# A change to a kernel

A Trainium2 kernel in Tile for eight cores. Each change is traced through the code before it is run; then its result is given, and at the end why.

## The inputs

From the reference program:

~~~python
kernel_name = 'mk_adj_resnorm_d1_adj_r2_b74223'
_drawn_inputs = setup_float32
def setup_float32(seed: int=0):
    np.random.seed(seed)
    _w = jnp.asarray
    def _rec_inputs():
        import jax
        import jax.numpy as jnp
        _gk = jax.random.key(0)
        x = -0.000125 + 0.9999 * jax.random.normal(jax.random.fold_in(_gk, 1), (16, 512, 512), jnp.float32)
        _a = jax.random.bernoulli(jax.random.fold_in(_gk, 2), 0.0078125, (16, 512, 512))
        _a = jnp.logical_or(_a, jnp.swapaxes(_a, -1, -2))
        _a = jnp.logical_or(_a, jnp.eye(512, dtype=bool))
        _af = _a.astype(jnp.float32)
        _af = _af * jax.random.uniform(jax.random.fold_in(_gk, 3), (16, 512, 512), jnp.float32, 0.05, 0.999994)
        adj = _af
        return (x, adj)
    x, adj = _rec_inputs()
    def _L0_gnn_setup():
        import jax, jax.numpy as jnp
        import numpy as np
        B, N, H, E = (64, 256, 512, 4)
        BN_EPS = 1e-05
        key = jax.random.key(0)
        ks = jax.random.split(key, 6)
        x = jax.random.normal(ks[0], (B, N, H), dtype=jnp.float32)
        adj = jax.random.uniform(ks[1], (B, N, N), dtype=jnp.float32)
        stdv = 1.0 / np.sqrt(H)
        expert_w = jax.random.uniform(ks[2], (E, H, H), minval=-stdv, maxval=stdv, dtype=jnp.float32)
        r_std = 1.0 / np.sqrt(H)
        router_w = jax.random.uniform(ks[3], (H, E), minval=-r_std, maxval=r_std, dtype=jnp.float32)
        router_b = jax.random.uniform(ks[4], (E,), minval=-r_std, maxval=r_std, dtype=jnp.float32)
        bn_gamma = jnp.ones((E, H), dtype=jnp.float32)
        bn_beta = jnp.zeros((E, H), dtype=jnp.float32)
        return {'x': x, 'adj': adj, 'router_w': router_w, 'router_b': router_b, 'expert_w': expert_w, 'bn_gamma': bn_gamma, 'bn_beta': bn_beta}
    _L0_gnn_all = _L0_gnn_setup()
    _L0_gnn_in = {k: v for k, v in _L0_gnn_all.items() if k in ('router_w', 'router_b', 'expert_w', 'bn_gamma', 'bn_beta')}
    del _L0_gnn_all
    return {'x': x, 'adj': adj, 'L0_gnn_router_w': _L0_gnn_in['router_w'], 'L0_gnn_router_b': _L0_gnn_in['router_b'], 'L0_gnn_expert_w': _L0_gnn_in['expert_w'], 'L0_gnn_bn_gamma': _L0_gnn_in['bn_gamma'], 'L0_gnn_bn_beta': _L0_gnn_in['bn_beta']}
def setup_float32(seed=0):
    import zlib
    import numpy as np
    out = dict(_drawn_inputs(seed))
    spreads = {'L0_gnn_bn_gamma': (1.0, 0.2), 'L0_gnn_bn_beta': (0.0, 0.1)}
    factors = {}
    for name, (base, spread) in spreads.items():
        noise = np.random.default_rng([zlib.crc32(name.encode()), seed]).standard_normal(out[name].shape)
        drawn = base * np.exp(spread * noise) if base else spread * noise
        out[name] = jnp.asarray(drawn.astype(out[name].dtype))
    for name, factor in factors.items():
        out[name] = (out[name] * factor).astype(out[name].dtype)
    return out
def setup_inputs():
    return {k: jnp.asarray(v).astype(jnp.bfloat16) for k, v in setup_float32(0).items()}
~~~

## The kernel

This version passes the check below.

~~~python
import contextlib
import numpy as np
from concourse import bass, mybir
from concourse.libnrt import PhysicalAddress, get_dma_mask_from_physical, logical_to_physical_core_id
BF = mybir.dt.bfloat16
F32 = mybir.dt.float32
U32 = mybir.dt.uint32
AF = mybir.ActivationFunctionType
ALU = mybir.AluOpType
AX = mybir.AxisListType
ET = mybir.EngineType
EPS = 1e-5
MSGS = [(0, 0, 1), (0, 1, 1), (0, 2, 1), (0, 3, 1), (1, 0, 2), (1, 2, 2)]
NMSG = len(MSGS)
NEAR, FAR = (1, 4, 5), (2, 3, 6, 7)
SEMS = [(0, (r,)) for r in NEAR + FAR] + [(1, NEAR)] + [(1, (r,)) for r in FAR] + [(i, g) for i in range(2, NMSG) for g in (NEAR, FAR)]
NSEM = 3 + len(SEMS)
SPLIT = ((0, 0), (0, 1))
WARM = (512, 512, 512, 256)
LAST = ((0, 192), (192, 384), (384, 512))
ROWS = 7 + len(LAST)
ACT_KC = 3
SUB_KC = (0, 1, 2)
def _sem(i, r):
    return 3 + next(k for k, (m, g) in enumerate(SEMS) if m == i and r in g)
def input_shard_spec():
    s = (("core_a", "core_b", "hbm"), None, None)
    return {"x": s, "adj": s}
def _consts():
    c = np.zeros((128, 160), np.float32)
    c[:, 0:128] = np.eye(128, dtype=np.float32)
    for p in range(128):
        row = min(p % ROWS, 7)
        for j in range(2):
            c[p, 128 + j * 4 + row % 4] = 1.0
        c[p, 144] = row // 4
        c[p, 145:149] = range(4)
    return c
def kernel(tc, ins, outs):
    nc = tc.nc
    out = outs[0]
    x_d, adj_d = ins["x"], ins["adj"]
    rw_d, rb_d = ins["L0_gnn_router_w"], ins["L0_gnn_router_b"]
    w_d, gam_d, bet_d = ins["L0_gnn_expert_w"], ins["L0_gnn_bn_gamma"], ins["L0_gnn_bn_beta"]
    cst_d = nc.inline_tensor(_consts(), name="gnn_consts")
    out_v = out.rearrange("b (p t) k -> p b t k", t=4)
    x_v = x_d.rearrange("b (p t) h -> b p t h", t=4)
    adj_v = adj_d.rearrange("b (p t) m -> b p t m", t=4)
    w_v = w_d.rearrange("e (c p) k -> p e c k", p=128)
    with contextlib.ExitStack() as es:
        sb = es.enter_context(tc.sbuf_pool(name="sb", bufs=1))
        ps_mm = es.enter_context(tc.psum_pool(name="psmm", bufs=6))
        ps_s = es.enter_context(tc.psum_pool(name="pss", bufs=2))
        def T(shape, dt, name):
            return sb.tile(shape, dt, name=name)
        adj = [T([128, 4, 512], BF, f"adj{b}") for b in range(2)]
        x = [T([128, 4, 512], BF, f"x{b}") for b in range(2)]
        adjT = [T([128, 4, 512], BF, f"adjT{b}") for b in range(2)]
        PT = [T([128, 4, 512], BF, f"PT{b}") for b in range(2)]
        W = [T([128, 4, 512], BF, f"W{b}") for b in range(2)]
        oT = [T([128, 4, 512], BF, "oT0")]
        yT = [T([128, 4, 512], BF, f"yT{b}") for b in range(2)]
        yo = [T([128, n, 512], BF, f"yo{i}") for i, (_, _, n) in enumerate(MSGS)]
        rx = [[T([128, n, 512], BF, f"rx{r}_{i}") for i, (_, _, n) in enumerate(MSGS)] for r in range(1, 8)]
        cst = T([128, 160], F32, "cst")
        ident = cst[:, 0:128]
        identb = T([128, 128], BF, "identb")
        onesb = T([128, 512], BF, "onesb")
        ones = T([128, 128], F32, "ones")
        eps = T([128, 1], F32, "eps")
        warm = T([128, 1], F32, "warm")
        rw = T([128, 4, 4], BF, "rw")
        rwf = T([128, 4, 4], F32, "rwf")
        prod = [T([128, 5, 4], F32, f"prod{b}") for b in range(2)]
        rb = T([1, 4], BF, "rb")
        gb = T([128, 2, 4, 4], BF, "gb")
        gbs = T([128, 2, 2, 4, 4], F32, "gbs")
        gbT = T([128, 2, 2, 4], F32, "gbT")
        s8 = [T([128, 8], F32, f"s8_{b}") for b in range(2)]
        mx8 = [T([128, 8], F32, f"mx8_{b}") for b in range(2)]
        idx8 = [T([128, 8], U32, f"idx8_{b}") for b in range(2)]
        idf = T([128, 2], F32, "idf")
        idd = T([ROWS, 1], F32, "idd")
        oh = T([128, 2, 4], F32, "oh")
        pts = [T([128, 4], F32, f"pts{b}") for b in range(2)]
        ptb = [T([128, 4, 2], BF, f"ptb{b}") for b in range(2)]
        st1 = T([128, ROWS], F32, "st1")
        st2 = T([128, ROWS], F32, "st2")
        pay0 = T([ROWS, 1], F32, "pay0")
        pay1 = T([ROWS, 128], F32, "pay1")
        pay2 = T([ROWS, 128], F32, "pay2")
        recv0 = T([8 * ROWS, 1], F32, "recv0")
        recv1 = T([8 * ROWS, 128], F32, "recv1")
        recv2 = T([8 * ROWS, 128], F32, "recv2")
        sel = T([8 * ROWS, 2, 4], BF, "sel")
        sels = T([8 * ROWS, 2, 4], F32, "sels")
        cnt = T([128, 2], F32, "cnt")
        rc = T([128, 2], F32, "rc")
        mean = T([128, 2, 4], F32, "mean")
        m2 = T([128, 2, 4], F32, "m2")
        rs = T([128, 2, 4], F32, "rs")
        betb = T([128, 2, 4], BF, "betb")
        nbeta = T([128, 2, 4], F32, "nbeta")
        junk = T([128, 512], BF, "junk")
        oG = [T([128, 4, 512], BF, f"oG{b}") for b in range(2)]
        nmg = T([128, 2, 4], F32, "nmg")
        shared = [recv0[:], recv1[:], recv2[:]] + [t[:] for r in rx for t in r]
        with tc.collective(replica_groups=[list(range(8))], shared_outs=shared, sems=NSEM + 1) as cc:
            with tc.manual_schedule(engines={ET.PE, ET.DVE, ET.Activation}):
                for t in range(4):
                    nc.sync.dma_start(out=adj[0][:, t:t + 1, :], in_=adj_v[0, :, t:t + 1, :])
                for s0, ns in ((0, 1), (1, 1), (2, 2)):
                    nc.sync.dma_start(out=x[0][:, s0:s0 + ns, :], in_=x_v[0, :, s0:s0 + ns, :])
                nc.sync.dma_start(out=rb[:], in_=rb_d[:].unsqueeze(0))
                nc.sync.dma_start(out=rw[:], in_=rw_d.rearrange("(c p) e -> p c e", p=128))
                nc.sync.dma_start(out=adj[1][:], in_=adj_v[1])
                nc.sync.dma_start(out=x[1][:], in_=x_v[1])
                for g, src in enumerate((gam_d, bet_d)):
                    nc.sync.dma_start(out=gb[:, g, :, :], in_=src.rearrange("e (c p) -> p e c", p=128))
                nc.gpsimd.memset(identb[:], 0.0)
                nc.gpsimd.affine_select(out=identb[:], in_=identb[:], compare_op=ALU.not_equal, fill=1.0, base=0, pattern=[[-1, 128]], channel_multiplier=1)
                nc.gpsimd.dma_start(out=cst[:], in_=cst_d[:, :])
                nc.vector.memset(onesb[:], 1.0)
                nc.vector.memset(eps[:], EPS)
                nc.vector.memset(ones[:], 1.0)
                nc.vector.memset(st1[:, 8:ROWS], 0.0)
                for b in range(2):
                    nc.vector.memset(s8[b][:], -3.0e38)
                    nc.vector.memset(prod[b][:, 4, :], 0.0)
                nc.scalar.activation(warm[:], eps[:], AF.Abs_reciprocal_sqrt)
                wps = ps_s.tile([128, 512], F32, name="wps", tag="s")
                for n in WARM:
                    nc.tensor.matmul(wps[:, 0:n], lhsT=onesb[:, 0:128], rhs=onesb[:, 0:n], start=True, stop=True)
                def transposes(b):
                    for t in range(4):
                        pt = ps_mm.tile([128, 4, 128], BF, name="pt", tag="mm")
                        for s in range(4):
                            nc.tensor.transpose(pt[:, s, :], adj[b][:, t, s:512:4], identb[:])
                        if b == 1 and t == 0:
                            route(0)
                        if t % 2 == 1:
                            nc.vector.tensor_copy(adjT[b][:, :, t * 128:(t + 1) * 128], pt[:])
                        else:
                            nc.scalar.copy(adjT[b][:, :, t * 128:(t + 1) * 128], pt[:])
                def colsum(b):
                    cs = ps_s.tile([128, 4], F32, name="cs", tag="s")
                    for hc in range(4):
                        for s in range(4):
                            nc.tensor.matmul(cs[:, hc:hc + 1], lhsT=x[b][:, s, hc * 128:(hc + 1) * 128], rhs=onesb[:, 0:1], start=(s == 0), stop=(s == 3))
                    nc.vector.tensor_tensor(prod[b][:, 0:4, :], rwf[:], cs[:].unsqueeze(2).broadcast_to([128, 4, 4]), op=ALU.mult)
                def route(b):
                    sc = ps_s.tile([128, 20], F32, name="sc", tag="s")
                    nc.tensor.matmul(sc[:], lhsT=ones[:], rhs=prod[b][:].rearrange("p c e -> p (c e)"), start=True, stop=True)
                    nc.vector.tensor_reduce(s8[b][:, 0:4], sc[:].rearrange("p (c e) -> p e c", c=5), axis=AX.X, op=ALU.add)
                    nc.vector.max(mx8[b][:], s8[b][:])
                    nc.vector.max_index(idx8[b][:], mx8[b][:], s8[b][:])
                    e = nc.sync.value_load(idx8[b][0:1, 0:1], min_val=0, max_val=3)
                    nc.sync.dma_start(out=W[b][:], in_=w_v[:, bass.ds(e, 1), :, :].rearrange("p o c k -> p (o c) k"))
                    nc.vector.tensor_copy(idf[:, b:b + 1], idx8[b][:, 0:1])
                def pmm(b, ps, hc, s):
                    nc.tensor.matmul(ps[:], lhsT=x[b][:, s, hc * 128:(hc + 1) * 128], rhs=adjT[b][:, s, :], start=(s == 0), stop=(s == 3))
                def evac_p(b, hc, ps):
                    if hc % 2 == 0:
                        nc.vector.tensor_scalar(PT[b][:, hc, :], ps[:], 1.0, 0.0, op0=ALU.mult, op1=ALU.add, accum_out=pts[b][:, hc:hc + 1])
                    else:
                        nc.scalar.activation(PT[b][:, hc, :], ps[:], AF.Identity, accum_out=pts[b][:, hc:hc + 1])
                def split_sums(b):
                    nc.vector.tensor_copy(ptb[b][:, :, 0], pts[b][:])
                    nc.vector.tensor_tensor(ptb[b][:, :, 1], pts[b][:], ptb[b][:, :, 0], op=ALU.subtract)
                def out_sums(b):
                    sm = ps_s.tile([128, 4, 2], F32, name="sm", tag="s")
                    for kc in range(4):
                        for hc in range(4):
                            nc.tensor.matmul(sm[:, kc, :], lhsT=W[b][:, hc, kc * 128:(kc + 1) * 128], rhs=ptb[b][:, hc, :], start=(hc == 0), stop=(hc == 3))
                    nc.vector.tensor_reduce(st1[:, 4 * b:4 * b + 4], sm[:], axis=AX.X, op=ALU.add)
                def square(ps, row, n0, n1):
                    nc.scalar.activation(junk[:, n0:n1], ps[:], AF.Square, accum_out=st2[:, row:row + 1])
                def omm(b, kc, n0, n1, row=None, sq=True):
                    row = 4 * b + kc if row is None else row
                    ps = ps_mm.tile([128, n1 - n0], F32, name="mm", tag="mm")
                    for hc in range(4):
                        nc.tensor.matmul(ps[:], lhsT=W[b][:, hc, kc * 128:(kc + 1) * 128], rhs=PT[b][:, hc, n0:n1], start=(hc == 0), stop=(hc == 3))
                    if sq:
                        square(ps, row, n0, n1)
                    return ps
                def centred(b, kc, n0, n1, src, eng=None):
                    (eng or nc.vector).tensor_scalar(oG[b][:, kc, n0:n1], src[:], mean[:, b, kc:kc + 1], gbT[:, 0, b, kc:kc + 1], op0=ALU.subtract, op1=ALU.mult)
                transposes(0)
                nc.vector.tensor_scalar(rwf[:], rw[:], 1.0 / 512.0, None, op0=ALU.mult)
                for b in range(2):
                    nc.vector.tensor_copy(prod[b][0:1, 4, :], rb[:])
                p0 = [ps_mm.tile([128, 512], F32, name="mm", tag="mm") for _ in range(4)]
                for n0 in (0, 256):
                    for s in range(2):
                        for hc in range(4):
                            nc.tensor.matmul(p0[hc][:, n0:n0 + 256], lhsT=x[0][:, s, hc * 128:(hc + 1) * 128], rhs=adjT[0][:, s, n0:n0 + 256], start=(s == 0 and n0 == 0), stop=False)
                for hc in range(4):
                    for s in range(2, 4):
                        pmm(0, p0[hc], hc, s)
                    if hc == 1:
                        colsum(0)
                    if hc == 2:
                        transposes(1)
                    evac_p(0, hc, p0[hc])
                colsum(1)
                for hc in range(4):
                    ps = ps_mm.tile([128, 512], F32, name="mm", tag="mm")
                    for s in range(4):
                        pmm(1, ps, hc, s)
                    if hc == 0:
                        route(1)
                    evac_p(1, hc, ps)
                nc.vector.tensor_tensor(oh[:], cst[:, 145:149].unsqueeze(1).broadcast_to([128, 2, 4]), idf[:].unsqueeze(2).broadcast_to([128, 2, 4]), op=ALU.is_equal)
                nc.vector.tensor_tensor(idd[:], idf[0:ROWS, 1:2], idf[0:ROWS, 0:1], op=ALU.subtract)
                nc.vector.scalar_tensor_tensor(pay0[:], idd[:], cst[0:ROWS, 144:145], idf[0:ROWS, 0:1], op0=ALU.mult, op1=ALU.add)
                inc = cc.remote_dma_broadcast_einops(recv0[:], pay0[:], remote_sem=cc.sems[0], local_sem=cc.sems[NSEM], repeat="R p c -> S (R p) c")
                cc.wait_inc(cc.sems[0], inc, acquire=[recv0[:]])
                for g in range(2):
                    nc.vector.tensor_tensor(gbs[:, g], gb[:, g].unsqueeze(1).broadcast_to([128, 2, 4, 4]), oh[:].unsqueeze(3).broadcast_to([128, 2, 4, 4]), op=ALU.mult)
                    nc.vector.tensor_reduce(gbT[:, g, :, :], gbs[:, g].rearrange("p j e c -> p j c e"), axis=AX.X, op=ALU.add)
                split_sums(1)
                def raw(kc):
                    ps = omm(0, kc, 0, 512, sq=False)
                    nc.vector.tensor_scalar(oT[0][:, kc, :], ps[:], 1.0, 0.0, op0=ALU.mult, op1=ALU.add, accum_out=st1[:, kc:kc + 1])
                    square(ps, kc, 0, 512)
                raw(0)
                nc.vector.scalar_tensor_tensor(sel[:], idf[0:8 * ROWS, :].unsqueeze(2).broadcast_to([8 * ROWS, 2, 4]), recv0[:], cst[0:8 * ROWS, 128:136].rearrange("p (j w) -> p j w", j=2), op0=ALU.is_equal, op1=ALU.mult)
                raw(1)
                nc.vector.tensor_copy(betb[:], gbT[:, 1, :, :])
                nc.vector.tensor_scalar(nbeta[:], gbT[:, 1, :, :], -1.0, None, op0=ALU.mult)
                raw(2)
                cps = ps_s.tile([128, 2], F32, name="cps", tag="s")
                nc.tensor.matmul(cps[:], lhsT=onesb[0:8 * ROWS, 0:128], rhs=sel[:, :, 0], start=True, stop=True)
                nc.vector.tensor_scalar(cnt[:], cps[:], 512.0, 1.0, op0=ALU.mult, op1=ALU.max)
                nc.vector.reciprocal(rc[:], cnt[:])
                nc.vector.tensor_tensor(sels[:], sel[:], rc[0:8 * ROWS, :].unsqueeze(2).broadcast_to([8 * ROWS, 2, 4]), op=ALU.mult)
                out_sums(1)
                raw(3)
                late = [(1, 0, 0, 512, omm(1, 0, 0, 512))]
                tp = ps_s.tile([ROWS, 128], F32, name="tp", tag="s")
                nc.tensor.transpose(tp[:], st1[:], ident)
                nc.vector.tensor_copy(pay1[:], tp[:])
                inc = cc.remote_dma_broadcast_einops(recv1[:], pay1[:], remote_sem=cc.sems[1], local_sem=cc.sems[NSEM], repeat="R p c -> S (R p) c")
                cc.wait_inc(cc.sems[1], inc, acquire=[recv1[:]])
                late.append((1, 1, 0, 512, omm(1, 1, 0, 512)))
                o12 = omm(1, 2, 0, 512)
                q1 = ps_s.tile([128, 2, 4], F32, name="q1", tag="s")
                nc.tensor.matmul(q1[:].rearrange("p j w -> p (j w)"), lhsT=recv1[:], rhs=sels[:].rearrange("p j w -> p (j w)"), start=True, stop=True)
                nc.vector.tensor_copy(mean[:], q1[:])
                nc.vector.scalar_tensor_tensor(m2[:], mean[:], -1.0, mean[:], op0=ALU.mult, op1=ALU.mult)
                nc.vector.scalar_tensor_tensor(nmg[:], mean[:], -1.0, gbT[:, 0, :, :], op0=ALU.mult, op1=ALU.mult)
                centred(0, 2, 0, 256, oT[0][:, 2, 0:256], nc.gpsimd)
                for a in late:
                    centred(*a)
                o13 = [omm(1, 3, n0, n1, 7 + i) for i, (n0, n1) in enumerate(LAST)]
                tiles = [(b, t) for b in range(2) for t in range(4)]
                z = {}
                def halves(ap):
                    return [ap.rearrange("p (c k) -> p c k", c=4)[:, 0:4:3, :], ap[:, 128:384].rearrange("p (c k) -> p c k", c=2)]
                def z_start(bt):
                    xt = x[bt[0]][:, bt[1], :]
                    if bt in SPLIT:
                        z[bt] = [ps_mm.tile([128, 2, 128], F32, name="mm", tag="mm") for _ in range(2)]
                        for zt, xh in zip(z[bt], halves(xt)):
                            nc.tensor.matmul(zt[:], lhsT=identb[:], rhs=xh, start=True, stop=False)
                    else:
                        z[bt] = [ps_mm.tile([128, 512], F32, name="mm", tag="mm")]
                        nc.tensor.matmul(z[bt][0][:], lhsT=identb[:], rhs=xt, start=True, stop=False)
                    for kc in SUB_KC:
                        nc.tensor.matmul(zs(bt, kc), lhsT=betb[:, bt[0], kc:kc + 1].broadcast_to([128, 128]), rhs=identb[:], start=False, stop=False)
                def zs(bt, kc):
                    if len(z[bt]) == 2:
                        return z[bt][kc in (1, 2)][:, kc // 2, :]
                    return z[bt][0][:, kc * 128:(kc + 1) * 128]
                tp2 = ps_s.tile([ROWS, 128], F32, name="tp2", tag="s")
                nc.tensor.transpose(tp2[:], st2[:], ident)
                z_start(tiles[0])
                nc.scalar.copy(pay2[:], tp2[:])
                inc = cc.remote_dma_broadcast_einops(recv2[:], pay2[:], remote_sem=cc.sems[2], local_sem=cc.sems[NSEM], repeat="R p c -> S (R p) c")
                cc.wait_inc(cc.sems[2], inc, acquire=[recv2[:]])
                cc.wait_inc(cc.sems[NSEM], 3 * nc.gpsimd.remote_dma_broadcast_local_sem_inc, acquire_for_writing=[pay0[:], pay1[:], pay2[:]], block_collective=True)
                for kc in (0, 3, 1):
                    centred(0, kc, 0, 512, oT[0][:, kc, :])
                centred(0, 2, 256, 512, oT[0][:, 2, 256:512])
                def centred_act(b, kc, n0, n1, src):
                    nc.scalar.activation(oG[b][:, kc, n0:n1], src[:], AF.Identity, bias=nmg[:, b, kc:kc + 1], scale=gbT[:, 0, b, kc:kc + 1])
                for (n0, n1), ps in zip(LAST, o13):
                    centred_act(1, 3, n0, n1, ps)
                q2 = ps_s.tile([128, 2, 4], F32, name="q2", tag="s")
                nc.tensor.matmul(q2[:].rearrange("p j w -> p (j w)"), lhsT=ident, rhs=m2[:].rearrange("p j w -> p (j w)"), start=True, stop=False)
                nc.tensor.matmul(q2[:].rearrange("p j w -> p (j w)"), lhsT=recv2[:], rhs=sels[:].rearrange("p j w -> p (j w)"), start=False, stop=True)
                nc.scalar.activation(rs[:], q2[:], AF.Abs_reciprocal_sqrt, bias=eps[:])
                z_start(tiles[1])
                z_start(tiles[2])
                def relu(b, n0, n1, kcs, eng=None):
                    for kc in kcs:
                        if kc == ACT_KC:
                            nc.scalar.activation(yT[b][:, kc, n0:n1], oG[b][:, kc, n0:n1], AF.Relu, bias=gbT[:, 1, b, kc:kc + 1], scale=rs[:, b, kc:kc + 1])
                        else:
                            (eng or nc.vector).tensor_scalar(yT[b][:, kc, n0:n1], oG[b][:, kc, n0:n1], rs[:, b, kc:kc + 1], nbeta[:, b, kc:kc + 1], op0=ALU.mult, op1=ALU.max)
                sm_ = {bt: [T([128, k], F32, f"{n}{bt[0]}{bt[1]}") for n, k in (("bs", 12), ("mv", 2), ("r", 1), ("nm", 1))] for bt in tiles}
                def tile_mm(bt):
                    b, t = bt
                    n = len(z[bt])
                    last = (3, 2) if n == 2 else (2,)
                    for kc in (0, 3, 1, 2):
                        nc.tensor.matmul(zs(bt, kc), lhsT=yT[b][:, kc, t * 128:(t + 1) * 128], rhs=identb[:], start=False, stop=(kc in last))
                def more(k):
                    z_start(tiles[k])
                def stats_part(bt, h):
                    bs = sm_[bt][0]
                    zt = z[bt][h]
                    nc.vector.bn_stats(bs[:, 6 * h:6 * h + 6], zt[:].rearrange("p c k -> p (c k)") if bt in SPLIT else zt[:])
                def stats_end(bt):
                    bs, mv, r_, nm = sm_[bt]
                    nc.vector.bn_aggr(mv[:], bs[:, 0:6 * len(z[bt])])
                    nc.scalar.activation(r_[:], mv[:, 1:2], AF.Abs_reciprocal_sqrt, bias=eps[:])
                def tile_out(bt):
                    bs, mv, r_, nm = sm_[bt]
                    i, u = next((i, bt[1] - t0) for i, (b, t0, n) in enumerate(MSGS) if b == bt[0] and t0 <= bt[1] < t0 + n)
                    nc.vector.scalar_tensor_tensor(nm[:], mv[:, 0:1], -1.0, r_[:], op0=ALU.mult, op1=ALU.mult)
                    if len(z[bt]) == 2:
                        ya, yb = halves(yo[i][:, u, :])
                        za, zb = z[bt]
                        nc.scalar.activation(ya, za[:], AF.Identity, bias=nm[:], scale=r_[:])
                        nc.vector.tensor_scalar(yb, zb[:], mv[:, 0:1], r_[:], op0=ALU.subtract, op1=ALU.mult)
                    else:
                        nc.scalar.activation(yo[i][:, u, :], z[bt][0][:], AF.Identity, bias=nm[:], scale=r_[:])
                relu(0, 0, 128, (3, 0, 1, 2))
                relu(0, 128, 256, (2,), nc.gpsimd)
                relu(0, 256, 512, (2,), nc.gpsimd)
                tile_mm((0, 0))
                relu(0, 128, 256, (3,))
                centred_act(1, 2, 0, 512, o12)
                stats_part((0, 0), 0)
                stats_part((0, 0), 1)
                stats_end((0, 0))
                relu(0, 128, 256, (0, 1))
                tile_mm((0, 1))
                tile_out((0, 0))
                relu(0, 256, 512, (3,))
                stats_part((0, 1), 0)
                stats_part((0, 1), 1)
                stats_end((0, 1))
                relu(0, 256, 512, (0, 1))
                tile_out((0, 1))
                z_start(tiles[3])
                tile_mm((0, 2))
                tile_mm((0, 3))
                z_start(tiles[4])
                z_start(tiles[5])
                stats_part((0, 2), 0)
                stats_end((0, 2))
                relu(1, 0, 512, (0,))
                tile_out((0, 2))
                z_start(tiles[6])
                stats_part((0, 3), 0)
                stats_end((0, 3))
                relu(1, 0, 512, (3, 1))
                tile_out((0, 3))
                z_start(tiles[7])
                relu(1, 0, 512, (2,))
                for t in range(4):
                    tile_mm((1, t))
                stats_part((1, 0), 0)
                stats_end((1, 0))
                for t in range(1, 4):
                    stats_part((1, t), 0)
                    stats_end((1, t))
                    tile_out((1, t - 1))
                tile_out((1, 3))
            def store(r, i, src, eng=nc.sync):
                b, t0, nt = MSGS[i]
                eng.dma_start(out=out_v[:, 2 * r + b, t0:t0 + nt, :], in_=src[:])
            for arm in tc.SwitchCoreId([ET.Pool, ET.SP]):
                rank = arm.logical % 8
                base = arm.logical - rank
                if rank == 0:
                    count = {r: get_dma_mask_from_physical(logical_to_physical_core_id(base + r, arm.node_id_4), arm.pa.phys).bit_count()
                             for r in range(1, 8)}
                    store(0, 0, yo[0])
                    for k, (i, group) in enumerate(SEMS):
                        eng = nc.gpsimd if group[0] in NEAR and (i, group[0]) != (0, 1) else nc.sync
                        if i > 0 and group == NEAR:
                            store(0, i, yo[i], nc.gpsimd)
                        cc.wait_inc(cc.sems[3 + k], sum(count[r] for r in group), acquire=[rx[r - 1][i][:] for r in group])
                        for r in group:
                            store(r, i, rx[r - 1][i], eng)
                else:
                    d = PhysicalAddress.from_phys(logical_to_physical_core_id(base, arm.node_id_4), node_id=arm.node_id_4)
                    mask = get_dma_mask_from_physical(arm.pa.phys, d.phys)
                    for i in range(NMSG):
                        cc.remote_dma(rx[rank - 1][i][:], yo[i][:], remote_sem=cc.sems[_sem(i, rank)],
                                      pid=d.pnc, routing_id=d.rid, dma_engine_mask=mask)
~~~

## The check

Each version is built for the chip and then run in the instruction-level simulator with its race detector on. The run must end, and the outputs must be finite and agree with the reference within bounds. A version can fail by a data race, a semaphore race, a deadlock, NaN or inf, wrong values, a read of memory that it has not written, or a refusal by the build. The simulator fills memory that was never written with NaN and refuses most reads of bytes that still belong to an earlier tile. Tile gives a tile its slot at its first write; tiles of one tag take their slots in the order in which the code first writes them, while other ready work may be reordered; a deadlock over slots is found when the kernel is built.

## Change 1, to the kernel above

~~~diff
--- before.py
+++ after.py
@@ -12,17 +12,20 @@
 EPS = 1e-5
 MSGS = [(0, 0, 1), (0, 1, 1), (0, 2, 1), (0, 3, 1), (1, 0, 2), (1, 2, 2)]
 NMSG = len(MSGS)
+PAIRS = ((1,), (2, 3), (4, 5), (6, 7))
 NEAR, FAR = (1, 4, 5), (2, 3, 6, 7)
-SEMS = [(0, (r,)) for r in NEAR + FAR] + [(1, NEAR)] + [(1, (r,)) for r in FAR] + [(i, g) for i in range(2, NMSG) for g in (NEAR, FAR)]
-NSEM = 3 + len(SEMS)
+SEMS = [(0, (r,)) for r in (1, 2, 4, 3, 5, 6, 7)] + [(1, NEAR), (1, (2, 3)), (1, (6, 7))] + [(i, g) for i in range(2, NMSG) for g in (NEAR, FAR)]
+NSEM = 1 + len(SEMS)
 SPLIT = ((0, 0), (0, 1))
 WARM = (512, 512, 512, 256)
 LAST = ((0, 192), (192, 384), (384, 512))
 ROWS = 7 + len(LAST)
 ACT_KC = 3
 SUB_KC = (0, 1, 2)
+def _slot(k):
+    return k if k < 2 else k + 1
 def _sem(i, r):
-    return 3 + next(k for k, (m, g) in enumerate(SEMS) if m == i and r in g)
+    return _slot(next(k for k, (m, g) in enumerate(SEMS) if m == i and r in g))
 def input_shard_spec():
     s = (("core_a", "core_b", "hbm"), None, None)
     return {"x": s, "adj": s}
@@ -60,8 +63,8 @@
         W = [T([128, 4, 512], BF, f"W{b}") for b in range(2)]
         oT = [T([128, 4, 512], BF, "oT0")]
         yT = [T([128, 4, 512], BF, f"yT{b}") for b in range(2)]
-        yo = [T([128, n, 512], BF, f"yo{i}") for i, (_, _, n) in enumerate(MSGS)]
-        rx = [[T([128, n, 512], BF, f"rx{r}_{i}") for i, (_, _, n) in enumerate(MSGS)] for r in range(1, 8)]
+        yo = [T([128, 4, 512], BF, f"yo{b}") for b in range(2)]
+        rx = {p: [T([128, len(p), n, 512], BF, f"rx{p[0]}_{i}") for i, (_, _, n) in enumerate(MSGS)] for p in PAIRS}
         cst = T([128, 160], F32, "cst")
         ident = cst[:, 0:128]
         identb = T([128, 128], BF, "identb")
@@ -104,7 +107,7 @@
         junk = T([128, 512], BF, "junk")
         oG = [T([128, 4, 512], BF, f"oG{b}") for b in range(2)]
         nmg = T([128, 2, 4], F32, "nmg")
-        shared = [recv0[:], recv1[:], recv2[:]] + [t[:] for r in rx for t in r]
+        shared = [recv0[:], recv1[:], recv2[:]] + [t[:] for p in PAIRS for t in rx[p]]
         with tc.collective(replica_groups=[list(range(8))], shared_outs=shared, sems=NSEM + 1) as cc:
             with tc.manual_schedule(engines={ET.PE, ET.DVE, ET.Activation}):
                 for t in range(4):
@@ -117,9 +120,9 @@
                 nc.sync.dma_start(out=x[1][:], in_=x_v[1])
                 for g, src in enumerate((gam_d, bet_d)):
                     nc.sync.dma_start(out=gb[:, g, :, :], in_=src.rearrange("e (c p) -> p e c", p=128))
+                nc.sync.dma_start(out=cst[:], in_=cst_d[:, :])
                 nc.gpsimd.memset(identb[:], 0.0)
                 nc.gpsimd.affine_select(out=identb[:], in_=identb[:], compare_op=ALU.not_equal, fill=1.0, base=0, pattern=[[-1, 128]], channel_multiplier=1)
-                nc.gpsimd.dma_start(out=cst[:], in_=cst_d[:, :])
                 nc.vector.memset(onesb[:], 1.0)
                 nc.vector.memset(eps[:], EPS)
                 nc.vector.memset(ones[:], 1.0)
@@ -317,15 +320,15 @@
                     nc.scalar.activation(r_[:], mv[:, 1:2], AF.Abs_reciprocal_sqrt, bias=eps[:])
                 def tile_out(bt):
                     bs, mv, r_, nm = sm_[bt]
-                    i, u = next((i, bt[1] - t0) for i, (b, t0, n) in enumerate(MSGS) if b == bt[0] and t0 <= bt[1] < t0 + n)
+                    y = yo[bt[0]][:, bt[1], :]
                     nc.vector.scalar_tensor_tensor(nm[:], mv[:, 0:1], -1.0, r_[:], op0=ALU.mult, op1=ALU.mult)
                     if len(z[bt]) == 2:
-                        ya, yb = halves(yo[i][:, u, :])
+                        ya, yb = halves(y)
                         za, zb = z[bt]
                         nc.scalar.activation(ya, za[:], AF.Identity, bias=nm[:], scale=r_[:])
                         nc.vector.tensor_scalar(yb, zb[:], mv[:, 0:1], r_[:], op0=ALU.subtract, op1=ALU.mult)
                     else:
-                        nc.scalar.activation(yo[i][:, u, :], z[bt][0][:], AF.Identity, bias=nm[:], scale=r_[:])
+                        nc.scalar.activation(y, z[bt][0][:], AF.Identity, bias=nm[:], scale=r_[:])
                 relu(0, 0, 128, (3, 0, 1, 2))
                 relu(0, 128, 256, (2,), nc.gpsimd)
                 relu(0, 256, 512, (2,), nc.gpsimd)
@@ -369,26 +372,46 @@
                     stats_end((1, t))
                     tile_out((1, t - 1))
                 tile_out((1, 3))
-            def store(r, i, src, eng=nc.sync):
+            def rows(b, t0, nt):
+                return yo[b][:, t0:t0 + nt, :]
+            def own(b, t0, nt, eng=nc.sync):
+                eng.dma_start(out=out_v[:, b, t0:t0 + nt, :], in_=rows(b, t0, nt))
+            def landed(i, r):
+                p = next(p for p in PAIRS if r in p)
+                return rx[p][i][:, p.index(r)]
+            def store(i, r, eng=nc.sync):
                 b, t0, nt = MSGS[i]
-                eng.dma_start(out=out_v[:, 2 * r + b, t0:t0 + nt, :], in_=src[:])
+                eng.dma_start(out=out_v[:, 2 * r + b, t0:t0 + nt, :], in_=landed(i, r))
+            def store_pair(i, p):
+                b, t0, nt = MSGS[i]
+                nc.sync.dma_start(out=out_v[:, 2 * p[0] + b:2 * p[-1] + b + 1:2, t0:t0 + nt, :], in_=rx[p][i][:])
             for arm in tc.SwitchCoreId([ET.Pool, ET.SP]):
                 rank = arm.logical % 8
                 base = arm.logical - rank
                 if rank == 0:
                     count = {r: get_dma_mask_from_physical(logical_to_physical_core_id(base + r, arm.node_id_4), arm.pa.phys).bit_count()
                              for r in range(1, 8)}
-                    store(0, 0, yo[0])
-                    for k, (i, group) in enumerate(SEMS):
-                        eng = nc.gpsimd if group[0] in NEAR and (i, group[0]) != (0, 1) else nc.sync
-                        if i > 0 and group == NEAR:
-                            store(0, i, yo[i], nc.gpsimd)
-                        cc.wait_inc(cc.sems[3 + k], sum(count[r] for r in group), acquire=[rx[r - 1][i][:] for r in group])
-                        for r in group:
-                            store(r, i, rx[r - 1][i], eng)
+                    def await_(i, group):
+                        k = SEMS.index((i, group))
+                        cc.wait_inc(cc.sems[_slot(k)], sum(count[r] for r in group), acquire=[landed(i, r) for r in group])
+                    own(0, 0, 1)
+                    for i, group in SEMS[:7]:
+                        await_(i, group)
+                        store(i, group[0], nc.gpsimd if group[0] in (4, 5) else nc.sync)
+                        if group == (5,):
+                            own(0, 1, 1, nc.gpsimd)
+                    for i, group in SEMS[7:]:
+                        await_(i, group)
+                        if group == NEAR and i == 2:
+                            own(0, 2, 2)
+                        elif group == NEAR and i > 3:
+                            own(*MSGS[i])
+                        for p in PAIRS:
+                            if p[0] in group:
+                                store_pair(i, p)
                 else:
                     d = PhysicalAddress.from_phys(logical_to_physical_core_id(base, arm.node_id_4), node_id=arm.node_id_4)
                     mask = get_dma_mask_from_physical(arm.pa.phys, d.phys)
                     for i in range(NMSG):
-                        cc.remote_dma(rx[rank - 1][i][:], yo[i][:], remote_sem=cc.sems[_sem(i, rank)],
+                        cc.remote_dma(landed(i, rank), rows(*MSGS[i]), remote_sem=cc.sems[_sem(i, rank)],
                                       pid=d.pnc, routing_id=d.rid, dma_engine_mask=mask)
~~~

### Trace

1. Hunks in order.
- Constants: `PAIRS` is new, `SEMS` is reordered, `NSEM = 1 + len(SEMS)`, and `_slot` maps an index of `SEMS` to a semaphore.
- Tiles: `yo` becomes two [128,4,512] tiles; `rx` becomes a dict of [128,len(p),n,512] tiles; `shared` lists them.
- The load of `cst` moves from `nc.gpsimd` to `nc.sync`, after the `gb` loads.
- `tile_out` writes `yo[bt[0]][:, bt[1], :]`.
- The arms: `rows`, `own`, `landed`, `store`, `store_pair`, `await_`, a new order of waits and stores on rank 0, and sliced operands in `cc.remote_dma`.

2. Semaphore numbering. `SEMS` holds 7 single entries for message 0, then 3 for message 1, then 4 × 2 = 8 for messages 2 to 5, so 18. `NSEM` is 19 and `sems=NSEM + 1` gives 20. `_slot` gives 0, 1, 3, 4, ..., 18 for k = 0, 1, 2, 3, ..., 17. The local semaphore is `cc.sems[19]`. No two entries of `SEMS` share a slot and slot 2 stays with `recv2` alone. However, slot 0 carries both the `recv0` broadcast and `(0,(1,))`, and slot 1 carries both `recv1` and `(0,(2,))`.

3. Can rank 1's increment of rank 0's `cc.sems[0]` arrive while rank 0 still waits there for `recv0`? Rank 1 sends `rows(0,0,1)`, written by `tile_out((0, 0))`. That needs `yT[0]`, which needs `rs`, which needs the matmul with `lhsT=recv2[:]`, hence rank 0's `pay2`. On rank 0, `sel` reads `recv0` on DVE before DVE writes `pay1`; the engines PE, DVE and Activation are in manual order. `pay1` precedes the `recv1` exchange, whose data the `q1` matmul reads on PE before PE transposes `st2` for `pay2`. So `pay2` leaves rank 0 only after its `recv0` wait has been met. The chain from the wait to rank 1's increment is complete.

4. The same for `cc.sems[1]` and rank 2. The `recv1` wait on rank 0 precedes the matmul `lhsT=recv1[:]`; PE then runs `nc.tensor.transpose(tp2[:], st2[:], ident)`; ACT copies `pay2`; the broadcast goes out; rank 2's `recv2` completes; rank 2 writes its output and sends. Ordered again. Slot 2 would have no such chain, because rank 0's `recv2` wait can lag behind a sender's; `_slot` skips exactly it.

5. Can the second wait on slot 0 be met by the old increments? Rank 0 has already received the `recv0` total there. The call is `wait_inc(sem, amount)`, given an increment, not an absolute value. Its body is not printed, and the Trainium skill does not say how it counts. By its name and argument it waits for a further `count[1]`; if it instead compared with the bare amount, the old total could satisfy it and the store of `rx` would race. No printed line shows that second behaviour, so this remains a residual risk.

6. Matching of increments to the other waits. `_sem(0, 5)` finds k = 4, slot 5; rank 0 waits `(0,(5,))` through `_slot(4)` = 5 for `count[5]`. `_sem(1, 3)` finds `(1,(2,3))`, k = 8, slot 9; the wait is for `count[2] + count[3]`. `_sem(5, 7)` finds `(5, FAR)`, k = 17, slot 18; the wait sums ranks 2, 3, 6 and 7. Every sender has one entry per message: for message 1, `NEAR` covers 1, 4, 5 and the pairs cover 2, 3 and 6, 7. A wait on a sum is met only when all its parts have arrived, so partial arrivals from two ranks cannot pass it. The Trainium skill's DMA page warns of two in-flight transfers sharing a semaphore where an intermediate threshold is awaited; here each shared semaphore is awaited only at the full total of its message.

7. Does a pair store read a half that has not landed? `SEMS[7:]` runs `(1,NEAR)`: `p[0]` in the group selects (1,) and (4,5), and the wait covers 1, 4, 5. `(1,(2,3))` selects (2,3); `(1,(6,7))` selects (6,7); `(5,FAR)`, the last trip, selects (2,3) and (6,7). Each selected pair lies wholly inside the awaited group, and `acquire` names each half through `landed`. For message 0, each store reads only the slice just awaited.

8. Shapes. `landed(0, 3)` is `rx[(2,3)][0][:, 1]`, [128,1,512], against `rows(0,0,1)`, [128,1,512]. `landed(5, 7)` is [128,2,512], against `rows(1,2,2)`, [128,2,512]. `store_pair(5, (6,7))` slices 13:16:2 on the batch dimension, rows 13 and 15, giving [128,2,2,512], equal to the source. For (1,) with b = 1 the slice is 3:4:2, one row. Dim 0 is the partition in all of them and later dims stay inside the row, as the skill's partition rule wants.

9. Is every output row written once? Rank 0's own rows: `own(0,0,1)` first, `own(0,1,1)` after `(0,(5,))`, `own(0,2,2)` at `(2,NEAR)`, `own(1,0,2)` at i = 4, `own(1,2,2)` at i = 5. At i = 3 nothing is due, since tile 3 went with tile 2. Ranks 1 to 7: 7 single stores for message 0, and all four pairs for messages 1 to 5. No row is missing or doubled, so the two queues need no order among their DRAM writes.

10. Merged `yo`. `tile_out` writes all eight tiles before the arms, the split ones by `halves(y)`: columns 0–127 and 384–511 on ACT, 128–383 on DVE, which is 512 columns. Stores and sends read slices, and Tile orders them behind the writers by its access history. No tile of `yo` is rewritten, so no reader can lose its bytes.

11. The `cst` move. Source and destination are both F32, so no cast is asked of the hardware descriptor path. The first readers are the `oh` operation and later `ident` in the `tp` transpose; Tile makes them wait for the load. It sits ahead of the value loads in the code and waits on none of them, so no cycle arises. On Pool the neighbours are the `identb` instructions, which do not touch `cst`.

12. Space: `yo` is 8 KiB per partition before and after, and `rx` 7 × 8 = 56 KiB before and after. Tile names `rx1_0` to `rx6_5`, `yo0` and `yo1` are unique.

13. Can the new wait order hang? Ranks 1 to 7 send all six messages without waiting for a rank 0 store. Rank 0 waiting for 2 and 4 before 3 only delays its own stores.

14. Weighing: the riskiest new access is the reuse of slots 0 and 1. The line that closes its ordering is the `lhsT=recv2[:]` matmul on the senders together with rank 0's earlier reads of `recv0` and `recv1`. The only doubts left concern `wait_inc` counting and sliced acquisition, whose bodies are not printed. No printed line leads to a failure, so the forecast is that the version passes.

Verdict before the run: it passes the check (chance of passing: 83 in 100).

### Result

The version passed the check.

## Why change 1 passed

A near version failed with a semaphore race:

~~~text
concourse.bass_interp.WorkerRaceCondition: Worker process crashed during simulation: 1 (exit code 1)
Worker 1 raised bass_rust.SemaphoreRace: SP (I-19180) waits for semaphore $104 collective_3_88 >= 16, which can be met by core 1 (I-840) (incremented it to 16) and also by core 1 (I-845) (incremented it to 96): on hardware the wait may pass after either.
~~~

From that version to this one (the hunks that bear on the fault; 5 others are left out):

~~~diff
--- before.py
+++ after.py
@@ -13,7 +13,8 @@
 MSGS = [(0, 0, 1), (0, 1, 1), (0, 2, 1), (0, 3, 1), (1, 0, 2), (1, 2, 2)]
 NMSG = len(MSGS)
+PAIRS = ((1,), (2, 3), (4, 5), (6, 7))
 NEAR, FAR = (1, 4, 5), (2, 3, 6, 7)
-SEMS = [(0, (r,)) for r in NEAR + FAR] + [(1, NEAR)] + [(1, (r,)) for r in FAR] + [(i, g) for i in range(2, NMSG) for g in (NEAR, FAR)]
-NSEM = 10
+SEMS = [(0, (r,)) for r in (1, 2, 4, 3, 5, 6, 7)] + [(1, NEAR), (1, (2, 3)), (1, (6, 7))] + [(i, g) for i in range(2, NMSG) for g in (NEAR, FAR)]
+NSEM = 1 + len(SEMS)
 SPLIT = ((0, 0), (0, 1))
 WARM = (512, 512, 512, 256)
@@ -22,6 +23,8 @@
 ACT_KC = 3
 SUB_KC = (0, 1, 2)
+def _slot(k):
+    return k if k < 2 else k + 1
 def _sem(i, r):
-    return 2 + r
+    return _slot(next(k for k, (m, g) in enumerate(SEMS) if m == i and r in g))
 def input_shard_spec():
     s = (("core_a", "core_b", "hbm"), None, None)
@@ -379,17 +392,26 @@
                     count = {r: get_dma_mask_from_physical(logical_to_physical_core_id(base + r, arm.node_id_4), arm.pa.phys).bit_count()
                              for r in range(1, 8)}
-                    store(0, 0, yo[0])
-                    for k, (i, group) in enumerate(SEMS):
-                        eng = nc.gpsimd if group[0] in NEAR and (i, group[0]) != (0, 1) else nc.sync
-                        if i > 0 and group == NEAR:
-                            store(0, i, yo[i], nc.gpsimd)
-                        for r in group:
-                            cc.wait_inc(cc.sems[_sem(i, r)], count[r], acquire=[rx[r - 1][i][:]])
-                        for r in group:
-                            store(r, i, rx[r - 1][i], eng)
+                    def await_(i, group):
+                        k = SEMS.index((i, group))
+                        cc.wait_inc(cc.sems[_slot(k)], sum(count[r] for r in group), acquire=[landed(i, r) for r in group])
+                    own(0, 0, 1)
+                    for i, group in SEMS[:7]:
+                        await_(i, group)
+                        store(i, group[0], nc.gpsimd if group[0] in (4, 5) else nc.sync)
+                        if group == (5,):
+                            own(0, 1, 1, nc.gpsimd)
+                    for i, group in SEMS[7:]:
+                        await_(i, group)
+                        if group == NEAR and i == 2:
+                            own(0, 2, 2)
+                        elif group == NEAR and i > 3:
+                            own(*MSGS[i])
+                        for p in PAIRS:
+                            if p[0] in group:
+                                store_pair(i, p)
                 else:
                     d = PhysicalAddress.from_phys(logical_to_physical_core_id(base, arm.node_id_4), node_id=arm.node_id_4)
                     mask = get_dma_mask_from_physical(arm.pa.phys, d.phys)
                     for i in range(NMSG):
-                        cc.remote_dma(rx[rank - 1][i][:], yo[i][:], remote_sem=cc.sems[_sem(i, rank)],
+                        cc.remote_dma(landed(i, rank), rows(*MSGS[i]), remote_sem=cc.sems[_sem(i, rank)],
                                       pid=d.pnc, routing_id=d.rid, dma_engine_mask=mask)
~~~

The likeliest place to break was the matching of increments to waits. In the near version `_sem` returned `2 + r`, so one sender's six messages all incremented one semaphore, and nothing ordered a later message's increments after rank 0's wait for an earlier one, or after the increments which that wait counted. The message shows it: SP waits for `>= 16`, and core 1 raises the count to 16 (I-840) and to 96 (I-845), six times 16. The waiting instruction is likely rank 0's SP store of message 0 from rank 1; the message gives no source line.

Here `_sem` looks up `(m, g)` in `SEMS`, so each sender uses a different slot for each message. A shared slot is announced once, with `sum(count[r] for r in group)`, and only the full total meets it.

Slots 0 and 1 do take a second use, after `recv0` and `recv1`. On these two slots `cc.wait_inc` itself holds nothing; the readers wait. On rank 0, `sel` reads `recv0`, and the `q1` matmul reads `recv1` on PE before the transpose that feeds `pay2`. Ranks 1 and 2 need that `pay2` through the `lhsT=recv2[:]` matmul before they have a result to send. Slot 2 has no such chain, and `_slot` skips it.

That one sender's unordered messages, when awaited separately, need different semaphores is read from the message; the Trainium skill's DMA page gives the same hazard for transfers in flight.

On a chip. No chip run of this version is shown, and a pass in the simulator leaves that open.

The trace in hindsight. The forecast was right. Steps 2, 3, 4 and 6 decided it: eighteen `SEMS` entries on slots 0 to 18 without 2, the `recv2` chain for the reused slots, and full totals on shared ones. Steps 5 and 13 speak of `cc.wait_inc` as waiting, which is not so there: the call only declares the gain, and the stores that read the acquired slices wait, those of ranks 2 and 3 on SP and that of rank 4 on Pool, so the wait for 4 does not delay the store of 3. Their conclusions stand. Step 5 rested on the unprinted body of `wait_inc` and left open whether the old count could meet the new wait; the run reported no race there, which settles it for the checker. The other doubt, sliced `acquire` through `landed`, is settled the same way. Step 6 cited the hazard of transfers sharing a semaphore and noted one entry per sender per message. It did not spell out one sender's successive messages on one semaphore, which is what the near version broke.

To carry over. When semaphores for remote sends are regrouped, list for each semaphore every increment that can arrive before its wait is met. One sender's successive unordered messages, when awaited separately, need different semaphores, and a reused semaphore needs a dependency chain to the later send from the earlier wait or from the increments which that wait counted.
